# A change to a kernel

A Trainium2 kernel in raw Bass. Each change is traced through the code before it is run; then its result is given, and at the end why.

## The inputs

From the reference program:

~~~python
kernel_name = 'mk_adj_preln_d4_adj_64_9318b7'
~~~

The reference program's inputs, by name, type and shape:

~~~text
x: float32 [4096, 64]
adj: float32 [4096, 4096]
L0_gnn_t: float32 [1]
L1_gnn_W: float32 [2, 128, 64]
L2_gnn_weight: float32 [64, 64]
L2_gnn_bias: float32 [64]
L3_gnn_t: float32 [1]
L3_gnn_B: float32 [64, 64]
L3_gnn_W1: float32 [65, 256]
L3_gnn_b1: float32 [256]
L3_gnn_W2: float32 [256, 64]
L3_gnn_b2: float32 [64]
~~~

## The kernel

This version passes the check below. Parts that the changes do not touch are left out, as marked.

~~~python
from contextlib import ExitStack
import numpy as np
import concourse.bass as bass
from concourse import mybir
ALU = mybir.AluOpType
ACT = mybir.ActivationFunctionType
AX_X = mybir.AxisListType.X
F32 = mybir.dt.float32
F16 = mybir.dt.float16
BF16 = mybir.dt.bfloat16
U16 = mybir.dt.uint16
P = 128
N = 4096
D = 64
NT = N // P
W = 512
NC = N // W
TQ = 2
NQ = NT // TQ
BLK = TQ * W
CH = 4 * D
# ... lines 22 to 24 left out
L0, L1A, L1B, L2, L3 = range(5)
SWEEPS = (L0, L1A, L1B, L3)
PAIRS = NQ // 2
PAIR = 2 * BLK
def cached_pairs(c):
    return (0, 4)
CACHE_SLOT = {}
for _c in range(NC):
    for _k in cached_pairs(_c):
        for _q in (2 * _k, 2 * _k + 1):
            CACHE_SLOT[_c, _q] = len(CACHE_SLOT)
NSLOTS = len(CACHE_SLOT)
# ... lines 37 to 42 stand in the diff
SCALE = 4096.0
NEIGH = 100
BIT = 128.0
L2_UNSCALE = 2.0 ** (127 - NEIGH) / SCALE
COLS = {}
# ... lines 48 to 54 stand in the diff
def sweep_no(p, c, i=NQ - 1):
    return NQ * (NC * SWEEPS.index(p) + c) + i
def nat_no(p, c, i=0):
    return {L0: c, L1A: 8 + c, L1B: 16 + 2 * c + i, L2: 32 + 2 * c + i, L3: 48 + c}[p]
def copied_no(p, c, i=0):
    return {L0: c, L1B: 8 + 2 * c + i, L2: 24 + c, L3: 32 + c}[p]
def tr_no(p, c, i=0):
    return {L1A: c, L1B: 8 + 2 * c + i, L2: 24 + c, L3: 32 + c}[p]
TOTALS = {L1A: (1, 2, 4, 5, 7, 9, 10, 12, 13, 15), L1B: (0, 3, 6, 8, 11, 14)}
def totalled_no(p, c, b):
    first, second = (TQ * len(TOTALS[k]) for k in (L1A, L1B))
    at = TQ * TOTALS[p].index(b) + TQ
    return (first - 1) * c + at - 1 if p == L1A else (first - 1) * NC + second * c + at
def totals_block(p, b):
    return b in TOTALS.get(p, ())
def row_no(p, c):
    return {L0: c, L1B: 8 + c, L2: 16 + c, L3: 24 + c}[p]
# ... lines 72 to 81 stand in the diff
def evac_no(c, b):
    on_dve = sum(k in EVAC_DVE for k in range(NQ))
    if b in EVAC_DVE:
        return on_dve * c + EVAC_DVE.index(b)
    return (NQ - on_dve) * c + sum(k not in EVAC_DVE for k in range(b))
LATE = (8,)
HT_PE = {L1B: 5, L2: 6}
HT_ACT = {L1B: 6, L2: 7}
ROW_STAGES = {"rows": 0, "centre": 2, "variance": 3, "norm": 5, "transpose": 5, "transposed": 9, "hidden": 9,
              "tanh0": 13, "tanh1": 14, "intra": 15}
ROW_STAGES_00 = {"rows": 9, "centre": 12, "variance": 14}
ROW_STAGES_0 = {"norm": 0, "transpose": 0, "transposed": 4, "hidden": 4, "tanh0": 7, "tanh1": 8, "intra": 9}
ROW_STAGES_1 = {"rows": 2, "centre": 5, "variance": 6, "norm": 8, "transpose": 8, "transposed": 11, "hidden": 11,
                "tanh0": 14, "tanh1": 15, "intra": 15}
STAGES_L1B = {0: 1, 1: 3, 3: 7, 4: 8, 5: 10, 6: 14, 7: 15}
QUICK = {L1A: {0: 0, 1: 1, 3: 4, 4: 5, 5: 6, 6: 7, 7: 9}, L1B: {0: 0, 1: 1, 3: 4},
         L2: {3: 2, 4: 3, 5: 5, 6: 7, 7: 8, 8: 8},
# ... lines 99 to 101 left out
def stages_after(p, c, b, before, before2):
    def at_block(stages, e):
        return [(k, e) for k, at in stages.items() if at == b]
    if p != L0 and c == 0:
# ... lines 106 to 111 left out
    if p == L1B:
        return at_block({8: 2}, before2) if before2 and b == 2 else at_block(STAGES_L1B, before)
    found = []
    if b % 2 and before:
        if before2 and p == L2 and 8 + b // 2 in LATE:
# ... lines 117 to 119 left out
def early_stages(p, c, before, before2):
    if p == L3 and c == 0:
        return [(k, before2) for k in LATE]
    if p == L2 and c == 0:
        return [(8, before2), (0, before), (1, before)]
    return []
def last_stages(before):
    return [(k, before) for k in SUM_STAGES]
def sweep_steps(step, finish):
    for p in range(5):
        for c in range(NC):
            before = (p, c - 1) if c else ((p - 1, NC - 1) if p else None)
# ... lines 132 to 142 stand in the diff
    with ExitStack() as ctx:
        def sb(name, shape, dt):
            return ctx.enter_context(nc.sbuf_tensor(name, shape, dt))
        def psum(name, shape, dt):
            return ctx.enter_context(nc.psum_tensor(name, shape, dt))
        def sem(name):
            return ctx.enter_context(nc.semaphore(name))
        cache = sb("cache", [P, NSLOTS * BLK], F32)
        land = sb("land", [P, LAND, PAIR], F32)
        X = [sb(f"X{i}", [P, NT * D], F32) for i in range(2)]
        uS = sb("uS", [P, MASKS * BLK], BF16)
        wS = sb("wS", [P, WRING * BLK], F16)
# ... lines 155 to 164 stand in the diff
        xin = sb("xin", [P, CH], F32)
        zS = sb("zS", [P, CH], F32)
        tS = sb("tS", [P, CH], F32)
        hS = sb("hS", [P, CH], F32)
        sideS = sb("sideS", [P, 2 * CH], F32)
        rowsum = sb("rowsum", [P, NT], F32)
        st = sb("st", [P, 16], F32)
        var = sb("var", [P, 8], F32)
        rstd = sb("rstd", [P, 8], F32)
        power = sb("power", [P, 8], F32)
        hbias = sb("hbias", [P, 2], F32)
        def totals(c):
# ... lines 177 to 182 stand in the diff
        pro = cache[:, (late_at + 2) * BLK:(late_at + 4) * BLK]
        pro_sq = cache[:, (late_at + 4) * BLK:(late_at + 6) * BLK]
        tri_f = cache[:, (late_at + 6) * BLK:(late_at + 7) * BLK]
        pro_stats = tri_f[:, 2 * P:2 * P + 4 * NT]
        def pro_stat(k, g, n=1):
            return pro_stats[:, k * NT + g * 8:k * NT + (g + n) * 8]
        def pro_group(t, g, n=1):
# ... lines 190 to 198 stand in the diff
        swept = sem("swept")
        totalled, sums_done, rowsum_ready = sem("totalled"), sem("sums_done"), sem("rowsum_ready")
        acc_evac = sem("acc_evac")
        nat_done, nat_evac, copy_used = sem("nat_done"), sem("nat_evac"), sem("copy_used")
        tr_done, tr_evac = sem("tr_done"), sem("tr_evac")
        h_ready = sem("h_ready")
        x_first, x_ready = sem("x_first"), sem("x_ready")
        hi_rows = sem("hi_rows")
        link = sem("link")
        const_ready = sem("const_ready")
        rows_in, rows_out = sem("rows_in"), sem("rows_out")
        rows_used, rows_ready = sem("rows_used"), sem("rows_ready")
        var_ready, rstd_ready = sem("var_ready"), sem("rstd_ready")
        mean_ready, centred = sem("mean_ready"), sem("centred")
        squared, scaled = sem("squared"), sem("scaled")
        power_ready = sem("power_ready")
# ... lines 215 to 221 stand in the diff
        side_step, side_ready = sem("side_step"), sem("side_ready")
        hidden_done, hidden_ready = sem("hidden_done"), sem("hidden_ready")
        intra_done = sem("intra_done")
        def wt(name, lo=0, hi=None, rows=(0, P)):
            a, b = COLS[name]
            return wts[rows[0]:rows[1], a + lo:(b if hi is None else a + hi)]
        def tile(x, t):
            return x[:, t * D:(t + 1) * D]
        def chunk(x, c):
            return x[:, c * CH:(c + 1) * CH]
        def halves(c, lo):
            v = X[1][:, c * CH:(c + 1) * CH].bitcast(F16).rearrange("p (t w) -> p t w", w=2 * D)
            return v[:, :, lo:lo + D]
        def tile16(t):
            return X[1][:, t * D:(t + 1) * D].bitcast(F16)
        def block_of(p, c, q):
            if (c, q) in CACHE_SLOT:
                at = CACHE_SLOT[c, q]
                return cache[:, at * BLK:(at + 1) * BLK]
            at = (q % 2) * BLK
            return land[:, LOAD_NO[p, c, q // 2] % LAND, at:at + BLK]
        def wait_landed(eng, p, c, q, first=False):
            if (c, q) not in CACHE_SLOT:
                n = LOAD_NO[p, c, q // 2]
                eng.wait_ge(landed[n % LAND], 16 * (n // LAND + 1))
            elif p == L0 or first:
                i = cached_pairs(c).index(q // 2)
                eng.wait_ge(cached_in[i], 16 * (cached_before(c, i) + 1))
        def masks(b):
            return uS[:, (b % MASKS) * BLK:(b % MASKS + 1) * BLK]
        def weights(b):
            return wS[:, (b % WRING) * BLK:(b % WRING + 1) * BLK]
        def left_weights(c):
            return lowS[:, (c % 2) * W:(c % 2 + 1) * W]
        def rows_t(j):
            return rowsT[:, j * P:(j + 1) * P]
        def nat_pair(j):
            return nat[:, 0:CH].rearrange("p (k j d) -> p j k d", k=2, j=2)[:, j]
        def rows4(t):
            return t[:, 0:CH].rearrange("p (t d) -> p t d", d=D)
        def spread(col):
            return col.rearrange("p (t o) -> p t o", o=1).to_broadcast([P, col.shape[1], D])
        def over_tiles(name):
            return wt(name).rearrange("p (o d) -> p o d", o=1).to_broadcast([P, 4, D])
        def weights_out(eng, ops, c, b):
            n = NQ * c + b
            eng.wait_ge(tri_done, n + 1)
# ... lines 269 to 271 left out
            w, of = weights(n).bitcast(U16), spare[:, 2 * k:2 * k + 2, :].rearrange("p a b -> p (a b)")
            if b in EVAC_DVE:
                ops.tensor_scalar(w, of, 0.0, None, ALU.max).then_inc(w_ready_dve, 1)
            else:
                ops.activation(w, of, ACT.Relu).then_inc(w_ready, 1)
        block = ctx.enter_context(nc.Block())
        @block.sync
        def _(sp):
            sp.dma_start(x_all, x_in).then_inc(x_in_s, 16)
            sp.dma_start(wts[:, :], wts_in).then_inc(wts_in_s, 16)
            sp.dma_start(tri_f[:, 0:2 * P], tri_in).then_inc(tri_in_s, 16)
            tile_counts = counts_d.rearrange("c (t k) w -> c t k w", k=2)
            def counts_for(g):
                if g < MASKS // 2:
                    sp.wait_ge(sums_done, 2 * g + 2)
                else:
                    sp.wait_ge(tri_done, 2 * (g - MASKS // 2) + 2)
                c, k = g // PAIRS, g % PAIRS
                at = (2 * k) % MASKS * BLK
# ... lines 291 to 321 stand in the diff
                            i = cached_pairs(c).index(k)
                            at = CACHE_SLOT[c, 2 * k]
                            if at >= late_at:
                                sp.wait_ge(swept, sweep_no(L0, 0) + 1)
                                sp.wait_ge(const_ready, 1)
                            if c:
                                sp.wait_ge(cached_in[i], 16 * cached_before(c, i))
                            sp.dma_start(cache[:, at * BLK:(at + 2) * BLK], rows).then_inc(cached_in[i], 16)
                        continue
                    n = LOAD_NO[p, c, k]
                    if n >= LAND:
                        pp, pc, pk = LOADS[n - LAND]
                        if pp != L2:
                            sp.wait_ge(swept, sweep_no(pp, pc, 2 * pk + 1) + 1)
                        if pp in (L0, L2):
                            sp.wait_ge(u_ready, mask_no(pp, pc, 2 * pk + 1) + 1)
                        for pq in (2 * pk, 2 * pk + 1):
# ... lines 339 to 344 stand in the diff
        @block.gpsimd
        def _(pool):
            def inverse_root(number, ntile, out=rstd, of=var):
                pool.wait_ge(var_ready, number + 1)
                nc.gpsimd.tensor_tensor(out[:, 0:ntile], of[:, 0:ntile], power[:, 0:ntile], ALU.pow)\
                    .then_inc(rstd_ready, 1)
            def layernorm(p, c):
                m = row_no(p, c)
                pool.wait_ge(rows_centred, m + 1)
                nc.gpsimd.tensor_tensor(hS[:, :], tS[:, :], tS[:, :], ALU.mult).then_inc(rows_squared, 1)
                inverse_root(norm_no(p, c), 4)
                pool.wait_ge(rstd_ready, norm_no(p, c) + 1)
                nc.gpsimd.tensor_tensor(rows4(tS), rows4(tS), spread(rstd[:, 0:4]), ALU.mult).then_inc(rows_scaled, 1)
            def side(c):
                out = sideS[:, (c % 2) * CH:(c % 2 + 1) * CH]
                if c >= 2:
                    pool.wait_ge(copy_used, copied_no(L3, c - 1))
                pool.wait_ge(nat_evac, nat_no(L2, c, 1) + 1)
                pool.wait_ge(rows_in, (row_no(L3, c) + 1) * 16)
                pool.wait_ge(rowsum_ready, c + 1)
                nc.gpsimd.tensor_tensor(rows4(out), rows4(chunk(X[0], c)), spread(rowsum[:, c * 4:(c + 1) * 4]),
                                        ALU.mult).then_inc(side_step, 1)
                pool.wait_ge(side_step, 2 * c + 1)
                nc.gpsimd.tensor_tensor(out, out, xin[:, :], ALU.add).then_inc(side_step, 1)
                pool.wait_ge(side_step, 2 * c + 2)
                nc.gpsimd.tensor_tensor(rows4(out), rows4(out), over_tiles("b2"), ALU.add).then_inc(side_ready, 1)
            def split_rows(c):
                hi, lo = halves(c, 0), halves(c, D)
                pool.wait_ge(nat_evac, nat_no(L1B, c, 1) + 1)
# ... lines 374 to 393 stand in the diff
                elif before and before[0] in (L0, L1B, L2):
# ... lines 395 to 402 stand in the diff
            nc.gpsimd.memset(power[:, :], -0.5).then_inc(power_ready, 1)
            pool.wait_ge(power_ready, 1)
            inverse_root(0, 8)
            pool.wait_ge(mean_ready, 1)
            for g in range(1, PRO_GROUPS):
                z, t = (pro_group(a, g).rearrange("p (t d) -> p t d", d=D) for a in (x_all, pro))
# ... lines 409 to 414 stand in the diff
            def xin_read(p, c):
                if p == L0:
                    act.wait_ge(rows_used, c + 1)
                elif p == L3:
                    act.wait_ge(side_ready, c + 1)
                else:
                    act.wait_ge(copy_used, copied_no(p, c, 0) + 1)
            def rows_transposed():
                nc.scalar.activation(rowsT[:, :], tr[:, 0:2 * P], ACT.Copy).then_inc(tr_evac, 1)
            def epilogue(at, e):
                p, c = e
                if at == ("rows" if p == L3 else 0) and p in rows_from:
                    if c:
                        xin_read(p, c - 1)
                    elif p != L0:
                        xin_read({L1B: L0, L2: L1B, L3: L2}[p], NC - 1)
                    act.dma_start(xin[:, :], chunk(rows_from[p], c)).then_inc(rows_in, 16)
                if at == 0 and p in (L1A, L1B):
# ... lines 433 to 436 left out
                if at == {L2: 0, L3: "sums"}.get(p, 1):
                    if p == L2:
                        act.wait_ge(weighed, c + 1)
                    elif p == L3:
# ... lines 441 to 446 left out
                    if p == L2:
                        last = nc.scalar.activation(accS[:, :], accA[:, c % 2, :], ACT.Copy, scale=L2_UNSCALE)
                    else:
                        last = nc.scalar.activation(accS[:, :], accA[:, c % 2, :], ACT.Copy)
                    last.then_inc(acc_evac, 1)
                if at == {L2: 2, L3: "summed"}.get(p, 3):
                    n = nat_no(p, c, 0)
                    act.wait_ge(nat_done, n + 1)
                    if p == L1A:
                        nc.scalar.activation(chunk(X[0], c), nat[:, 0:CH], ACT.Tanh).then_inc(nat_evac, 1)
                    else:
                        if copied_no(p, c):
                            act.wait_ge(copy_used, copied_no(p, c))
                        nc.scalar.activation(natS[:, :], nat[:, 0:CH],
                                             ACT.Tanh if p == L1B else ACT.Copy).then_inc(nat_evac, 1)
                if at == ("transposed" if p == L3 else HT_ACT.get(p, None)):
                    act.wait_ge(tr_done, tr_no(p, c, 1 if p == L1B else 0) + 1)
                    rows_transposed()
                if at == 8 and p in (L1B, L2):
                    act.wait_ge(nat_done, nat_no(p, c, 1) + 1)
                    if p == L1B:
                        act.wait_ge(copy_used, copied_no(p, c, 1))
                        nc.scalar.activation(natS[:, :], nat[:, 0:CH], ACT.Copy, scale=SCALE).then_inc(nat_evac, 1)
                    else:
                        nc.scalar.activation(chunk(X[0], c), nat[:, 0:CH], ACT.Copy).then_inc(nat_evac, 1)
                if p == L3 and at in ("tanh0", "tanh1"):
# ... lines 473 to 476 left out
                    nc.scalar.activation(hidS[:, h * W:(h + 1) * W].rearrange("p (k w) -> p k w", k=2),
                                         spare[:, 2 * h:2 * h + 2, 0:W // 2], ACT.Tanh,
                                         bias=hbias[:, h:h + 1]).then_inc(hidden_ready, 1)
                if at == ("store" if p == L3 else 7) and p in rows_to:
                    if p in (L1B, L3):
                        act.wait_ge(copy_used, copied_no(p, c, 0) + 1)
                    else:
                        act.wait_ge(rows_ready, (c if p == L0 else NC + c) + 1)
                    act.dma_start(chunk(rows_to[p], c), zS[:, :]).then_inc(rows_out, 16)
                if p == L0 and at == 4:
                    act.wait_ge(counted, NQ * (c + 1))
                    if c:
                        act.wait_ge(count_ready, c)
                    nc.scalar.activation(upperS, spare[D:P, c % 2, :], ACT.Copy).then_inc(count_half, 1)
# ... lines 491 to 496 stand in the diff
            def step(p, c, before, before2):
                for k, e in early_stages(p, c, before, before2):
                    epilogue(k, e)
                for b in range(NQ):
                    main(p, c, b)
                    for k, e in stages_after(p, c, b, before, before2):
                        epilogue(k, e)
            def finish(before):
                for k, e in last_stages(before):
                    epilogue(k, e)
                act.wait_ge(rows_out, 16 * 4 * NC)
# ... lines 508 to 510 left out
            for g in range(1, PRO_GROUPS):
                act.wait_ge(scaled, g)
                nc.scalar.activation(pro_group(X[0], g), pro_group(pro, g), ACT.Relu, scale=float(np.sqrt(D)))\
# ... lines 514 to 516 left out
        def _(dve):
# ... lines 518 to 525 left out
            def centre(z, t, ntile):
                zv, tv = (a.rearrange("p (t d) -> p t d", d=D) for a in (z, t))
                L(nc.vector.tensor_reduce(st[:, 0:ntile], zv, AX_X, ALU.add))
# ... lines 529 to 539 left out
            def norm_rows(p, c, to):
                dve.wait_ge(rows_scaled, row_no(p, c) + 1)
                nc.vector.tensor_scalar(to, tS[:, :], 0.0, float(np.sqrt(D)), ALU.max, ALU.mult).then_inc(h_ready, 1)
            def epilogue(at, e):
# ... lines 544 to 554 left out
                if p == L0:
                    here = chunk(X[0], c)
                    if at == 3:
# ... lines 558 to 560 left out
                        nc.vector.tensor_tensor(tS[:, :], here, natS[:, :], ALU.mult).then_inc(copy_used, 1)
                        dve.wait_ge(copy_used, copied_no(L0, c) + 1)
                        L(nc.vector.tensor_reduce(st[:, 0:4], rows4(tS), AX_X, ALU.add))
                    if at == 4:
                        L(nc.vector.tensor_scalar(st[:, 8:12], st[:, 0:4], -0.01, 1.0, ALU.mult, ALU.add))
                        rows_in_sbuf()
                        rows_written()
                        nc.vector.scalar_tensor_tensor(out=tS[:, :], in0=here, scalar=-0.1,
                                                       in1=xin[:, :], op0=ALU.mult, op1=ALU.add).then_inc(rows_used, 1)
                        dve.wait_ge(rows_used, k + 1)
                        nc.vector.tensor_tensor(rows4(zS), rows4(tS), spread(st[:, 8:12]), ALU.add)\
# ... lines 572 to 574 left out
                        centre_rows(zS[:, :])
                    if at == 6:
                        variance_rows(p, c)
                    if at == 7:
                        norm_rows(p, c, chunk(X[1], c))
                        dve.wait_ge(count_half, c + 1)
# ... lines 581 to 586 stand in the diff
                        dve.wait_ge(sums_done, c + 1)
                        nc.vector.tensor_scalar(rowsum[:, c * 4:(c + 1) * 4], sums_p, -1.0, None, ALU.mult)\
                            .then_inc(rowsum_ready, 1)
                    if at == 3:
                        sums_in()
                        rows_in_sbuf()
                        rows_written()
                        new = zS if p == L1B else tS
                        nc.vector.tensor_tensor(new[:, :], xin[:, :], natS[:, :], ALU.add).then_inc(copy_used, 1)
                        dve.wait_ge(copy_used, copied_no(p, c, 0) + 1)
                        if p == L2:
                            nc.vector.tensor_tensor(rows4(zS), rows4(tS), over_tiles("bias"), ALU.add)\
                                .then_inc(rows_ready, 1)
                            dve.wait_ge(rows_ready, NC + c + 1)
# ... lines 601 to 605 left out
                else:
                    side = sideS[:, (c % 2) * CH:(c % 2 + 1) * CH]
# ... lines 608 to 615 left out
                    if at == "result":
# ... lines 617 to 619 left out
                        nc.vector.tensor_tensor(zS[:, :], side, natS[:, :], ALU.add).then_inc(copy_used, 1)
            def main(p, c, b):
                if totals_block(p, b):
                    wait_landed(dve, p, c, b, first=True)
                    of, total = block_of(p, c, b), totals(c)
                    if p == L1A and b == TOTALS[L1A][0]:
                        if c == 0:
                            dve.wait_ge(counted, NQ * NC)
                        nc.vector.tensor_tensor(total, of[:, 0:W], of[:, W:BLK], ALU.add).then_inc(totalled, 1)
                    else:
                        for i in range(TQ):
# ... lines 631 to 649 stand in the diff
                    main(p, c, b)
                    for k, e in stages_after(p, c, b, before, before2):
                        epilogue(k, e)
            def finish(before):
                for k, e in last_stages(before):
                    epilogue(k, e)
# ... lines 656 to 658 left out
            L(nc.vector.tensor_tensor(s0, t, t, ALU.mult))
            variance(s0, 8)
            L(nc.vector.tensor_reduce(pro_stat(0, 1, PRO_GROUPS - 1),
                                      pro_group(x_all, 1, PRO_GROUPS - 1).rearrange("p (t d) -> p t d", d=D), AX_X,
                                      ALU.add))
            nc.vector.tensor_scalar(pro_stat(1, 1, PRO_GROUPS - 1), pro_stat(0, 1, PRO_GROUPS - 1), -1.0 / D, None,
                                    ALU.mult).then_inc(mean_ready, 1)
            dve.wait_ge(rstd_ready, 1)
            tv = t.rearrange("p (t d) -> p t d", d=D)
            L(nc.vector.tensor_tensor(tv, tv, spread(rstd[:, 0:8]), ALU.mult))
            nc.vector.tensor_scalar(pro_group(X[0], 0), t, 0.0, float(np.sqrt(D)), ALU.max, ALU.mult).then_inc(x_first, 1)
            for g in range(1, PRO_GROUPS):
                dve.wait_ge(squared, g)
                L(nc.vector.tensor_reduce(pro_stat(0, g), pro_group(pro_sq, g).rearrange("p (t d) -> p t d", d=D), AX_X,
                                          ALU.add))
                nc.vector.tensor_scalar(pro_stat(2, g), pro_stat(0, g), D * EPS, None, ALU.add).then_inc(var_ready, 1)
            for g in range(1, PRO_GROUPS):
                t = pro_group(pro, g).rearrange("p (t d) -> p t d", d=D)
                dve.wait_ge(rstd_ready, g + 1)
                nc.vector.tensor_tensor(t, t, spread(pro_stat(3, g)), ALU.mult).then_inc(scaled, 1)
# ... lines 679 to 682 left out
            nc.vector.scalar_tensor_tensor(out=hbias[:, :], in0=wt("w1t"), scalar=wt("t"), in1=wt("b1"),
                                           op0=ALU.mult, op1=ALU.add).then_inc(const_ready, 1)
            sweep_steps(step, finish)
        @block.tensor
        def _(pe):
# ... lines 688 to 693 left out
            def transposed(of):
                for j in (0, 2, 1, 3):
                    half = (j // 2) * D
                    last = nc.tensor.matmul(tr[half:half + D, (j % 2) * P:(j % 2 + 1) * P], of(j), wt("ident"),
                                            start=True, stop=True)
                last.then_inc(tr_done, 1)
            def epilogue(at, e):
                p, c = e
                if at == 0 and p in (L1A, L1B):
                    tr_free(tr_no(p, c, 0))
# ... lines 704 to 709 stand in the diff
                        for j in range(2):
                            nc.tensor.matmul(nat_pair(j), rows_t(j), wt(f"wx{k}"), start=(j == 0), stop=False)
                    pe.wait_ge(acc_evac, NC * p + c + 1)
                    if p in (L1A, L1B):
                        for j in range(4):
                            last = nc.tensor.matmul(nat[:, j * D:(j + 1) * D], accS[:, j * P:(j + 1) * P],
                                                    wt(f"wagg{k}"), start=False, stop=(j == 3))
                    else:
                        for j in range(4):
# ... lines 719 to 732 stand in the diff
                    transposed(lambda j: tile(hS, j))
                if at == {L1B: 6, L2: 8}.get(p):
                    nat_free(nat_no(p, c, 1))
                    pe.wait_ge(tr_evac, tr_no(p, c, 1 if p == L1B else 0) + 1)
                    for j in range(2):
                        last = nc.tensor.matmul(nat_pair(j), rows_t(j), wt("l2w" if p == L1B else "bT"),
                                                start=True, stop=True)
                    last.then_inc(nat_done, 1)
                if at == "hidden":
# ... lines 742 to 744 left out
                    for h in range(2):
                        for k in range(2):
                            half = (k * D, (k + 1) * D)
                            last = nc.tensor.matmul(spare[:, 2 * h + k, 0:W // 2], wt("w1", h * P, (h + 1) * P, half),
                                                    rowsT[half[0]:half[1], :], start=True, stop=True)
                    last.then_inc(hidden_done, 1)
                if at == "intra":
                    pe.wait_ge(hidden_ready, 2 * c + 2)
                    for h in range(2):
                        last = nc.tensor.matmul(accA[h * D:(h + 1) * D, c % 2, :], wt("w2", h * D, (h + 1) * D),
                                                hidS[:, h * W:(h + 1) * W], start=False, stop=True)
                    last.then_inc(intra_done, 1)
            def rows_ready_for(p, part):
                if p == L0:
# ... lines 759 to 762 left out
                elif p == L1A:
                    pe.wait_ge(h_ready, row_no(L0, part) + 1)
                else:
                    pe.wait_ge(nat_evac, (nat_no(L1A, part) if p == L1B else nat_no(L2, part, 1)) + 1)
            def main(p, c, b, before):
# ... lines 768 to 778 left out
                for k in range(TQ):
                    last = nc.tensor.matmul(accA[k * D:(k + 1) * D, c % 2, :], tile(X[p % 2], TQ * b + k),
                                            of[:, k * W:(k + 1) * W], start=(b == 0), stop=(b == NQ - 1 and p != L3))
                last.then_inc(swept, 1)
                if p == L0 and b:
                    count(c, b - 1)
                elif p == L0 and c:
                    count(c - 1, NQ - 1)
            def count(c, b):
                pe.wait_ge(u_ready, mask_no(L0, c, b) + 1)
                if b == 0 and c >= 2:
                    pe.wait_ge(count_ready, c - 1)
                for k in range(TQ):
                    t = TQ * b + k
                    last = nc.tensor.matmul(spare[k * D:(k + 1) * D, c % 2, :], later[:, 2 * (NT - t):2 * (2 * NT - t)],
                                            masks(b)[:, k * W:(k + 1) * W], start=(b == 0), stop=(b == NQ - 1))
                last.then_inc(counted, 1)
            def weights_ready(n):
                c, b = n // NQ, n % NQ
                pe.wait_ge(w_ready_dve if b in EVAC_DVE else w_ready, evac_no(c, b) + 1)
            def triangle(c, b):
                n, g = NQ * c + b, PAIRS * c + b // 2
                pe.wait_ge(u_ready, mask_no(L2, c, b) + 1)
                pe.wait_ge(counts_in[g % (MASKS // 2)], 16 * (g // (MASKS // 2) + 1))
                if n >= 2:
                    weights_ready(n - 2)
                for k in range(TQ):
                    last = nc.tensor.matmul(spare[:, 2 * (b % 2) + k, :], triA[:, :], masks(b)[:, k * W:(k + 1) * W],
                                            start=True, stop=True)
                last.then_inc(tri_done, 1)
            def weigh(c, b):
                n = NQ * c + b
                weights_ready(n)
                if c == 0 and b % 2 == 0:
                    pe.wait_ge(copy_used, copied_no(L1B, b // 2, 1) + 1)
                for k in range(TQ):
                    last = nc.tensor.matmul(accA[:, c % 2, :], tile16(TQ * b + k),
                                            weights(n)[:, k * W:(k + 1) * W].bitcast(BF16),
# ... lines 817 to 825 stand in the diff
                for k, e in early_stages(p, c, before, before2):
                    epilogue(k, e)
# ... lines 828 to 837 stand in the diff
                    for pair in (14, 15):
                        weigh(before[1], pair)
                for b in range(NQ):
                    main(p, c, b, before)
                    for k, e in stages_after(p, c, b, before, before2):
# ... lines 843 to 848 left out
def kernel(x, adj, L0_gnn_t, L1_gnn_W, L2_gnn_weight, L2_gnn_bias, L3_gnn_t, L3_gnn_B, L3_gnn_W1,
           L3_gnn_b1, L3_gnn_W2, L3_gnn_b2):
    import concourse.bacc as bacc
    from concourse.bass_utils import run_bass_kernel_spmd
    def host(a):
        return np.asarray(a)
# ... lines 855 to 860 stand in the diff
        wts[0:a.shape[0], lo:hi] = a
    def put_twice(name, a):
        lo, hi = COLS[name]
        for h in range(2):
            wts[h * D:(h + 1) * D, lo:hi] = a
    def put_diagonal(name, a):
        lo, hi = COLS[name]
        for h in range(2):
            wts[h * D:(h + 1) * D, lo + h * D:lo + (h + 1) * D] = a
    for k in range(2):
        put_twice(f"wagg{k}", host(L1_gnn_W)[k, 0:D])
        put_diagonal(f"wx{k}", host(L1_gnn_W)[k, D:2 * D])
    put_diagonal("l2w", host(L2_gnn_weight))
    put_diagonal("bT", host(L3_gnn_B).T)
    put_twice("w1", host(L3_gnn_W1)[0:D])
    put("w2", host(L3_gnn_W2).reshape(2, P, D).transpose(1, 0, 2).reshape(P, 2 * D))
    put("w1t", host(L3_gnn_W1)[D].reshape(2, P).T)
    put("b1", host(L3_gnn_b1).reshape(2, P).T)
    put("t", np.broadcast_to(host(L3_gnn_t).reshape(1, 1), (P, 1)))
    put("bias", np.broadcast_to(host(L2_gnn_bias).reshape(1, D), (P, D)))
    put("b2", np.broadcast_to(host(L3_gnn_b2).reshape(1, D), (P, D)))
    put("ident", np.eye(P, dtype=np.float32))
# ... lines 883 to 897 stand in the diff
    gnn_kernel(nc, *args, out)
    r = run_bass_kernel_spmd(nc, [arrays], core_ids=[0])
    got = r.results[0]["out_rows"]
    return np.ascontiguousarray(got.reshape(P, NT, D).transpose(1, 0, 2)).reshape(N, D)
~~~

## The check

Each version is built for the chip and then run in the instruction-level simulator with its race detector on. The run must end, and the outputs must be finite and agree with the reference within bounds. A version can fail by a data race, a semaphore race, a deadlock, NaN or inf, wrong values, a read of memory that it has not written, or a refusal by the build. The simulator fills memory that was never written with NaN and refuses most reads of bytes that still belong to an earlier tile.

## Change 1, to the kernel above

~~~diff
--- before.py
+++ after.py
@@ -37,6 +37,10 @@
 MOST_CACHED = max(len(cached_pairs(_c)) for _c in range(NC))
 def cached_before(c, i):
     return sum(len(cached_pairs(k)) > i for k in range(c))
+L0_LOADS = [(c, k) for c in range(NC) for k in range(PAIRS)]
+for _k in cached_pairs(1):
+    L0_LOADS.remove((1, _k))
+    L0_LOADS.insert(L0_LOADS.index((0, 6)), (1, _k))
 LAND = 4
 LOADS = [(p, c, k) for p in range(5) for c in range(NC) for k in range(PAIRS) if (c, 2 * k) not in CACHE_SLOT]
 LOAD_NO = {what: i for i, what in enumerate(LOADS)}
@@ -48,7 +52,7 @@
 _at = 0
 for _name, _n in (("wagg0", D), ("wx0", P), ("wagg1", D), ("wx1", P), ("l2w", P), ("bT", P), ("w1", 256),
                   ("w2", 2 * D), ("w1t", 2), ("b1", 2), ("t", 1), ("bias", D), ("b2", D),
-                  ("ident", P), ("join", D), ("ones", 1)):
+                  ("ident", P), ("join", D), ("ones", 1), ("full", 1)):
     COLS[_name] = (_at, _at + _n)
     _at += _n
 NCOLS = _at
@@ -72,10 +76,11 @@
 def norm_no(p, c):
     return PRO_GROUPS + row_no(p, c)
 MASKS = 8
+LEAD = 4
 AHEAD = 3
 WRING = 4
 EVAC_DVE = (4, 12)
-EVAC_LAG = 3
+EVAC_LAG = 1
 LAST = P - 1
 def mask_no(p, c, b):
     return (0 if p == L0 else NQ * NC) + NQ * c + b
@@ -132,11 +137,11 @@
             before2 = (p, c - 2) if c > 1 else ((p - 1, NC - 2) if p and c == 0 else None)
             step(p, c, before, before2)
     finish((L3, NC - 1))
-def gnn_kernel(nc, x_in, adj_in, wts_in, tri_in, out):
+def gnn_kernel(nc, x_in, adj_in, left_in_d, wts_in, tri_in, out):
     x1_d = nc.dram_tensor("x1_rows", (P, NT * D), F32, kind="Internal").ap()
     x2_d = nc.dram_tensor("x2_rows", (P, NT * D), F32, kind="Internal").ap()
     x3_d = nc.dram_tensor("x3_rows", (P, NT * D), F32, kind="Internal").ap()
-    left_d = nc.dram_tensor("left_rows", (1, NT * P), F16, kind="Internal").ap()
+    left_d = nc.dram_tensor("left_weights", (NC, 2 * NT, W), U16, kind="Internal").ap()
     counts_d = nc.dram_tensor("counts", (NC, 2 * NT, W), BF16, kind="Internal").ap()
     rows_from = {L0: x_in, L1B: x1_d, L2: x2_d, L3: x3_d}
     rows_to = {L0: x1_d, L1B: x2_d, L2: x3_d, L3: out}
@@ -155,10 +160,8 @@
         wts = sb("wts", [P, NCOLS], F32)
         triA = sb("triA", [P, P], BF16)
         later = sb("later", [P, 4 * NT], BF16)
-        loS = sb("loS", [NT, P], F16)
-        loadjS = sb("loadjS", [NT, W], F32)
-        locntS = sb("locntS", [NT, W], BF16)
-        lowS = sb("lowS", [NT, 2 * W], U16)
+        loS = sb("loS", [2 * NT, P], F16)
+        lowS = sb("lowS", [2 * NT, 2 * W], U16)
         accS = sb("accS", [P, W], F32)
         rowsT = sb("rowsT", [P, 2 * P], F32)
         natS = sb("natS", [P, CH], F32)
@@ -177,6 +180,9 @@
             return uS[:, :].bitcast(F32)[:, c * W:(c + 1) * W]
         upperS = wS[0:D, :].bitcast(F32)[:, 0:W]
         countS = wS[0:D, :].bitcast(BF16)[:, 2 * W:3 * W]
+        loadjS = wS[0:D, :].bitcast(F32)[:, 2 * W:3 * W]
+        lolaterS = wS[0:D, :].bitcast(BF16)[:, 3 * W:4 * W]
+        loweightS = wS[0:D, :].bitcast(U16)[:, 6 * W:7 * W]
         hidS = uS[:, :].bitcast(F32)[:, 0:2 * W]
         late_at = NSLOTS - 8
         x_all = cache[:, late_at * BLK:(late_at + 2) * BLK]
@@ -190,9 +196,9 @@
             return t[:, g * 8 * D:(g + n) * 8 * D]
         accA = psum("accA", [P, 2, W], F32)
         spare = psum("spare", [P, 4, W], F32)
-        sums_p = spare[:, 0, 0:4]
         nat = psum("nat", [P, W], F32)
         tr = psum("tr", [P, W], F32)
+        sums_p = nat[:, CH:CH + 4]
         landed = [sem(f"landed{i}") for i in range(LAND)]
         cached_in = [sem(f"cached_in{i}") for i in range(MOST_CACHED)]
         wts_in_s, tri_in_s, x_in_s = sem("wts_in"), sem("tri_in"), sem("x_in")
@@ -215,7 +221,9 @@
         u_ready = sem("u_ready")
         counted, count_half, count_ready, counts_out = sem("counted"), sem("count_half"), sem("count_ready"), sem("counts_out")
         counts_in = [sem(f"counts_in{i}") for i in range(MASKS // 2)]
-        left_in, left_rows, left_step, left_ready = sem("left_in"), sem("left_rows"), sem("left_step"), sem("left_ready")
+        left_adj, left_later, left_made, left_out = sem("left_adj"), sem("left_later"), sem("left_made"), sem("left_out")
+        left_in = [sem(f"left_in{i}") for i in range(2)]
+        left_rows, cleared = sem("left_rows"), sem("cleared")
         tri_done = sem("tri_done")
         w_ready, w_ready_dve, w_used, weighed = sem("w_ready"), sem("w_ready_dve"), sem("w_used"), sem("weighed")
         rows_centred, rows_squared, rows_scaled = sem("rows_centred"), sem("rows_squared"), sem("rows_scaled")
@@ -291,31 +299,42 @@
                 sp.dma_start(uS[LAST:P, at:at + 2 * BLK].rearrange("o (t w) -> o t w", w=W),
                              tile_counts[c, 4 * k:4 * k + 4, 0].rearrange("(o t) w -> o t w", o=1))\
                     .then_inc(counts_in[g % (MASKS // 2)], 16)
+            def left_adjacency(c):
+                if c:
+                    sp.wait_ge(left_later, c)
+                else:
+                    sp.wait_ge(cleared, 1)
+                sp.dma_start(loadjS[1:2 * NT:2, :], left_in_d[:, c * W:(c + 1) * W]).then_inc(left_adj, 16)
             def left_over(c):
-                if c:
-                    sp.wait_ge(left_ready, c)
-                rows = adj_in.rearrange("(b p) (t w) -> p b t w", p=P, t=2 * TQ)
-                for k in range(PAIRS):
-                    sp.dma_start(loadjS[4 * k:4 * k + 4, :], rows[LAST, c * PAIRS + k]).then_inc(left_in, 16)
-                sp.dma_start(locntS[:, :], tile_counts[c, :, 1]).then_inc(left_in, 16)
+                if c >= 2:
+                    sp.wait_ge(weighed, c - 1)
+                sp.dma_start(left_weights(c), left_d[c]).then_inc(left_in[c % 2], 16)
+            def left_rows_of(c):
+                sp.wait_ge(cleared, 1)
+                sp.wait_ge(copy_used, copied_no(L1B, c, 1) + 1)
+                for t in range(4 * c, 4 * c + 4):
+                    sp.dma_start(loS[2 * t + 1:2 * t + 2, :], tile16(t)[LAST:P, :]).then_inc(left_rows, 16)
             def after_masks(g):
                 for i in range(counts_to[0], min(g + AHEAD, PAIRS * NC - 1) + 1):
                     counts_for(i)
                     counts_to[0] = i + 1
-                if g % PAIRS == 3 and g // PAIRS + 1 < NC:
+                if g % PAIRS == 3 and 1 < g // PAIRS + 1 < NC:
                     left_over(g // PAIRS + 1)
-                if g == 6:
-                    sp.wait_ge(copy_used, copied_no(L1B, NC - 1, 1) + 1)
-                    sp.dma_start(left_d, X[1][LAST:P, :].bitcast(F16)).then_inc(left_rows, 16)
-                    sp.wait_ge(left_rows, 16)
-                    sp.dma_start(loS[:, :], left_d.rearrange("o (t w) -> (o t) w", w=2 * D)).then_inc(left_rows, 16)
+                if g in (2, 6):
+                    left_rows_of(NC - 2 if g == 2 else NC - 1)
             counts_to = [0]
             def step(p, c, before, before2):
                 if p == L2 and c == 0:
                     sp.wait_ge(counts_out, 16 * NC)
+                    sp.wait_ge(left_out, 16 * NC)
                     left_over(0)
+                    left_over(1)
                     after_masks(0)
-                for k in range(PAIRS):
+                if p == L1B and c >= 2:
+                    left_rows_of(c - 2)
+                if (p, c) == (L1A, 0):
+                    left_adjacency(NC - 1)
+                for c, k in [(c, k) for k in range(PAIRS)] if p != L0 else L0_LOADS[c * PAIRS:(c + 1) * PAIRS]:
                     rows = adj_in[(c * PAIRS + k) * P:(c * PAIRS + k + 1) * P, :]
                     if (c, 2 * k) in CACHE_SLOT:
                         if p == L0:
@@ -339,6 +358,8 @@
                             if totals_block(pp, pq):
                                 sp.wait_ge(totalled, totalled_no(pp, pc, pq))
                     sp.dma_start(land[:, n % LAND, :], rows).then_inc(landed[n % LAND], 16)
+                    if p == L0 and k == 5 and c:
+                        left_adjacency(c - 1)
                     if n >= LAND and pp == L2:
                         after_masks(PAIRS * pc + pk)
             sweep_steps(step, lambda before: None)
@@ -374,20 +395,7 @@
                 nc.gpsimd.tensor_copy(hi, rows4(natS)).then_inc(hi_rows, 1)
                 pool.wait_ge(hi_rows, c + 1)
                 nc.gpsimd.tensor_tensor(lo, rows4(natS), hi, ALU.subtract).then_inc(copy_used, 1)
-            def left_over(c):
-                w = left_weights(c)
-                pool.wait_ge(left_in, 16 * (PAIRS + 1) * (c + 1))
-                if c >= 2:
-                    pool.wait_ge(weighed, c - 1)
-                nc.gpsimd.tensor_scalar(loadjS[:, :], loadjS[:, :], 0.0, -NEIGH * BIT, ALU.is_equal, ALU.mult)\
-                    .then_inc(left_step, 1)
-                pool.wait_ge(left_step, 2 * c + 1)
-                nc.gpsimd.tensor_tensor(loadjS[:, :], loadjS[:, :], locntS[:, :], ALU.subtract).then_inc(left_step, 1)
-                pool.wait_ge(left_step, 2 * c + 2)
-                nc.gpsimd.tensor_scalar(w, loadjS[:, :], NEIGH * BIT, 0.0, ALU.add, ALU.max).then_inc(left_ready, 1)
             def step(p, c, before, before2):
-                if p == L2 and c == 0:
-                    left_over(0)
                 if p == L3 and c == 1:
                     layernorm(L3, 0)
                     side(0)
@@ -395,8 +403,6 @@
                     layernorm(*before)
                     if before[0] == L1B:
                         split_rows(before[1])
-                if p == L2 and c + 1 < NC:
-                    left_over(c + 1)
                 if p == L3 and c:
                     layernorm(p, c)
                     side(c)
@@ -409,6 +415,8 @@
                 nc.gpsimd.tensor_tensor(t, z, spread(pro_stat(1, g)), ALU.add).then_inc(centred, 1)
             for g in range(1, PRO_GROUPS):
                 inverse_root(g, 8, pro_stat(3, g), pro_stat(2, g))
+            nc.gpsimd.memset(loS[:, :], 0.0)
+            nc.gpsimd.memset(loadjS, 0.0).then_inc(cleared, 1)
             sweep_steps(step, lambda before: None)
         @block.scalar
         def _(act):
@@ -491,6 +499,13 @@
                 if p == L0 and at == 7:
                     act.wait_ge(count_ready, c + 1)
                     act.dma_start(counts_d[c], countS).then_inc(counts_out, 16)
+                    act.wait_ge(left_later, c + 1)
+                    if c:
+                        act.wait_ge(left_out, 16 * c)
+                    nc.scalar.activation(loweightS, lolaterS, ACT.Relu, bias=wt("full", rows=(0, D)),
+                                         scale=-BIT * BIT).then_inc(left_made, 1)
+                    act.wait_ge(left_made, c + 1)
+                    act.dma_start(left_d[c], loweightS).then_inc(left_out, 16)
             def main(p, c, b):
                 if p == L2 and b not in EVAC_DVE:
                     weights_out(act, nc.scalar, c, b)
@@ -581,6 +596,12 @@
                         if c:
                             dve.wait_ge(counts_out, 16 * c)
                         nc.vector.tensor_tensor(countS, upperS, spare[0:D, c % 2, :], ALU.add).then_inc(count_ready, 1)
+                        dve.wait_ge(left_adj, 16 * (c + 1))
+                        dve.wait_ge(count_ready, c + 1)
+                        if c:
+                            dve.wait_ge(left_made, c)
+                        nc.vector.scalar_tensor_tensor(out=lolaterS, in0=loadjS, scalar=0.0, in1=countS,
+                                                       op0=ALU.is_equal, op1=ALU.max).then_inc(left_later, 1)
                 elif p in (L1B, L2):
                     at = at - 1 if p == L2 else at
                     if at == 3 and p == L1B:
@@ -631,19 +652,26 @@
                             dve.wait_ge(totalled, totalled_no(p, c, b) - TQ + i)
                             nc.vector.tensor_tensor(total, total, of[:, i * W:(i + 1) * W], ALU.add)\
                                 .then_inc(totalled, 1)
-                if p in (L0, L2):
-                    n = NQ * c + b
-                    wait_landed(dve, p, c, b)
-                    if n >= MASKS:
-                        dve.wait_ge(counted if p == L0 else tri_done, n - MASKS + 1)
-                    elif p == L2:
-                        dve.wait_ge(sums_done, b + 1)
-                    rows = P if p == L0 else LAST
-                    nc.vector.tensor_scalar(masks(b)[0:rows, :], block_of(p, c, b)[0:rows, :], 0.0, None, ALU.not_equal)\
-                        .then_inc(u_ready, 1)
+                if p == L0:
+                    mask(p, c, b)
+                if p == L2 and NQ * c + b + LEAD < NQ * NC:
+                    mask(p, (NQ * c + b + LEAD) // NQ, (b + LEAD) % NQ)
                 if p == L2 and b - EVAC_LAG in EVAC_DVE:
                     weights_out(dve, nc.vector, c, b - EVAC_LAG)
+            def mask(p, c, b):
+                n = NQ * c + b
+                wait_landed(dve, p, c, b)
+                if n >= MASKS:
+                    dve.wait_ge(counted if p == L0 else tri_done, n - MASKS + 1)
+                elif p == L2:
+                    dve.wait_ge(sums_done, b + 1)
+                rows = P if p == L0 else LAST
+                nc.vector.tensor_scalar(masks(b)[0:rows, :], block_of(p, c, b)[0:rows, :], 0.0, None, ALU.not_equal)\
+                    .then_inc(u_ready, 1)
             def step(p, c, before, before2):
+                if p == L2 and c == 0:
+                    for b in range(LEAD):
+                        mask(p, c, b)
                 for k, e in early_stages(p, c, before, before2):
                     epilogue(k, e)
                 for b in range(NQ):
@@ -704,6 +732,14 @@
                     transposed(lambda j: tile(X[p % 2], 4 * c + j))
                 if at == ("sums" if p == L3 else 1):
                     nat_free(nat_no(p, c, 0))
+                    if p == L1B:
+                        pe.wait_ge(totalled, totalled_no(L1B, c, TOTALS[L1B][-1]))
+                        if c:
+                            pe.wait_ge(rowsum_ready, c)
+                        for j in range(4):
+                            last = nc.tensor.matmul(sums_p[:, j:j + 1], totals(c)[:, j * P:(j + 1) * P], wt("ones"),
+                                                    start=True, stop=True)
+                        last.then_inc(sums_done, 1)
                     if p in (L1A, L1B):
                         pe.wait_ge(tr_evac, tr_no(p, c, 0) + 1)
                         k = 0 if p == L1A else 1
@@ -719,14 +755,6 @@
                             last = nc.tensor.matmul(nat[:, j * D:(j + 1) * D], accS[:, j * P:(j + 1) * P],
                                                     wt("join"), start=True, stop=True)
                     last.then_inc(nat_done, 1)
-                    if p == L1B:
-                        pe.wait_ge(totalled, totalled_no(L1B, c, TOTALS[L1B][-1]))
-                        if c:
-                            pe.wait_ge(rowsum_ready, c)
-                        for j in range(4):
-                            last = nc.tensor.matmul(sums_p[:, j:j + 1], totals(c)[:, j * P:(j + 1) * P], wt("ones"),
-                                                    start=True, stop=True)
-                        last.then_inc(sums_done, 1)
                 if at == ("transpose" if p == L3 else HT_PE.get(p, None)):
                     tr_free(tr_no(p, c, 1 if p == L1B else 0))
                     pe.wait_ge(h_ready, row_no(p, c) + 1)
@@ -817,9 +845,9 @@
                                             start=(b == 0 and k == 0), stop=False)
                 last.then_inc(w_used, 1)
                 if b == NQ - 1:
-                    pe.wait_ge(left_ready, c + 1)
+                    pe.wait_ge(left_in[c % 2], 16 * (c // 2 + 1))
                     if c == 0:
-                        pe.wait_ge(left_rows, 32)
+                        pe.wait_ge(left_rows, 16 * NT)
                     nc.tensor.matmul(accA[:, c % 2, :], loS[:, :], left_weights(c).bitcast(BF16),
                                      start=False, stop=True).then_inc(weighed, 1)
             def step(p, c, before, before2):
@@ -828,10 +856,8 @@
                 s = NC * p + c
                 if p == L1A and c == 0:
                     count(NC - 1, NQ - 1)
-                if p == L1B and c == 0:
+                if p == L2 and c == 0:
                     pe.wait_ge(count_ready, NC)
-                if p == L2 and c == 0:
-                    pe.wait_ge(rowsum_ready, NC)
                 if s >= 2:
                     pe.wait_ge(acc_evac, s - 1)
                 if p == L3 and c == 0:
@@ -855,6 +881,7 @@
     x_rows = np.ascontiguousarray(host(x).reshape(NT, P, D).transpose(1, 0, 2)).reshape(P, NT * D)
     blocks = np.ascontiguousarray(host(adj).reshape(NC, W, PAIRS, 2 * TQ, P).transpose(0, 2, 4, 3, 1))
     blocks = blocks.reshape(NC * PAIRS * P, PAIR)
+    left = np.ascontiguousarray(host(adj)[:, LAST::P].T)
     wts = np.zeros((P, NCOLS), np.float32)
     def put(name, a):
         lo, hi = COLS[name]
@@ -883,15 +910,16 @@
     eye = np.eye(D, dtype=np.float32)
     put("join", np.concatenate([eye, eye], 0))
     put("ones", np.ones((P, 1), np.float32))
+    put("full", np.full((P, 1), NEIGH * BIT, np.float32))
     i, j = np.arange(P)[:, None], np.arange(P)[None, :]
     tri = np.zeros((P, 2 * P), np.float32)
     tri[:, 0:P] = np.where(i > j, -BIT, np.where(i == j, NEIGH * BIT, 0.0))
     tri[:, LAST] = 0.0
     tri[:, P:P + 2 * NT:2] = 1.0
-    tri[:, P + 1:P + 2 * NT:2] = BIT
+    tri[:, P + 1:P + 2 * NT:2] = 1.0 / BIT
     tri[LAST, P + 2 * NT] = 1.0
     nc = bacc.Bacc("TRN2", target_bir_lowering=False, num_devices=1, dynamic_dma_scratch_size=SCRATCH)
-    arrays = {"x_rows": x_rows, "adj_blocks": blocks, "weights": wts, "triangles": tri}
+    arrays = {"x_rows": x_rows, "adj_blocks": blocks, "adj_left": left, "weights": wts, "triangles": tri}
     args = [nc.dram_tensor(n, a.shape, mybir.dt.from_np(a.dtype), kind="ExternalInput").ap()
             for n, a in arrays.items()]
     out = nc.dram_tensor("out_rows", (P, NT * D), F32, kind="ExternalOutput").ap()
~~~

### Trace

1. The diff, in order.
   - `L0_LOADS`: load order in sweep L0.
   - Column "full" in `wts`; `LEAD = 4`; `EVAC_LAG` 3 to 1.
   - New input `left_in_d`; `left_d` becomes (8, 64, 512) U16.
   - `loS` and `lowS` grow to 64 partitions; `loadjS`, `lolaterS`, `loweightS` alias `wS`.
   - `sums_p` moves from bank `spare[0]` to `nat[:, 256:260]`.
   - New semaphores `left_adj`, `left_later`, `left_made`, `left_out`, `left_in[2]`, `cleared`.
   - SP gets new DMAs; Pool loses `left_over` and gains two memsets; ACT and DVE make the left weights at L0 stage 7.
   - DVE masks run four blocks ahead in L2.
   - PE issues the sums before the nat matmuls; its `count_ready` wait moves to L2 and `rowsum_ready, NC` goes.
   - The host writes 1/BIT in the odd `later` columns.

2. Do the `wS` aliases overlap? In bytes: `upperS` 0-2048, `countS` 2048-3072, `lolaterS` 3072-4096, `loadjS` 4096-6144, `loweightS` 6144-7168 of 8192. They are disjoint. The weight ring takes them over in L2. SP waits `left_out, 16 * NC` before `after_masks(0)`, PE's triangle waits `counts_in`, and ACT/DVE wait `tri_done`. That orders the last readers before the first ring write.

3. Values. Odd rows of `countS` hold count/128, exact in BF16 to count 256. `lolaterS` is max(adj==0, count/128). ACT gives relu(12800 - 16384*x): 12800 - 128*count for a neighbour, 0 when adj is 0, the old formula. Even rows of `loadjS` are memset to 0, so x >= 1 and the weight is 0; even rows of `loS` are 0 as well. Host `left` is [32, 4096], and each slice [32, 512] fits `loadjS[1:64:2]`. Bias `wt("full", rows=(0, D))` is [64,1] in SBUF; ACT reads it after `left_later`, which follows the DVE `hbias` read of `wts`.

4. L0 loads. The list starts (0,0)..(0,5),(1,0),(1,4), then (0,6),(0,7),(1,1)... The non-cached order is unchanged, so `LOAD_NO` still fits. `left_adjacency(c-1)` is issued at (c,5) for c = 1..7, and `left_adjacency(7)` at L1A. At (1,5) SP waits `cleared`, which depends only on the prologue. At (c,5) it waits `left_later >= c-1`, an increment DVE makes from loads already issued. DVE needs `left_adj` 16(c+1), and each DMA waits for the previous reader. No cycle.

5. Countersteps. `left_made` c is awaited before `lolaterS` is overwritten, `left_out` 16c before `loweightS` is overwritten, `counts_out` before `countS` is. The two Pool memsets precede the strided DMA through `cleared`; each Pool core takes instructions in order, so the second completing covers the first.

6. Does `left_rows_of(c - 2)` at the head of L1B step c deadlock? It waits for `split_rows(c-2)`, which needs ACT stage 8 after b=2 of step c. ACT first does stage 0 after b=1, needing PE's transpose after blocks 0 and 1. Those come from cached pair 0, not from a held-back load. Pool's layernorm belongs to step c-1. It stalls prefetch but moves on. Final count: 32 DMAs, 512 = `16 * NT`.

7. L2 start. DVE masks 0..3 first; block 2 needs pair 1, which SP issues after `after_masks(0)`, which waits `sums_done` up to 8. PE's sums for (L1B,7) run in its early stages and need `rowsum_ready` 7 and `totalled`, both made in L1B. They do not need the masks. Mask 7, in main b=3, waits `sums_done` 8 too; same source. `weights_out` for 4 at b=5 follows mask 9 (cached pair 4); for 12 at b=13 it follows mask 17 (cached pair 0). Neither mask waits on a load.

8. `left_over(c)`, c >= 2, waits `weighed >= c-1`, so `lowS` half c%2 has been consumed. `left_in[c % 2]` target 16*(c//2+1): c=0 16, c=2 32, c=7 64. At most one DMA per semaphore is in flight.

9. Who touches bank `nat` around `sums_p`? PE, stage 1 of (L1B, c): `nat_free`, four matmuls into `nat[:, 256:260]` with `sums_done`, then, in the same stage, `nat_pair(j)` matmuls and the `wagg` matmuls into `nat[:, 0:256]`, ending in `nat_done`. The start flag of `nat_pair(0)` clears bits, not the sums' bytes, so the values survive.

10. What orders DVE's read? At stage 3 it does `dve.wait_ge(sums_done, c + 1)` and then reads `sums_p`; `sums_in()` comes only afterwards. Take c=2 in step 3: PE reaches `sums_done` 3 and goes on to `tr_evac` and the nat matmuls. DVE's earlier waits in that step are landings and `totalled` for blocks 0, 3, 6. The landing of pair 3 comes from a load held on `swept` of the previous sweep's pair 7, before PE's stage 1. Nothing carries the completion of the nat matmuls to DVE. The read of bank `nat`, all four quadrants, is therefore unordered against PE writes to the same bank and quadrants.

11. The same read against ACT: ACT reads `nat[:, 0:CH]` at stage 3 after `nat_done`, and DVE holds no wait on `nat_evac` before `sums_p`. That pair is unordered as well. The Trainium skill's PSUM page says two engines in one bank and quadrant collide at any column, reads against reads included, and that the guard must be by bank. Previously `sums_p` lay in `spare` bank 0, idle in L1B apart from the sums themselves.

12. Does the next write to the bank close it? The second matmul (L1B, c, 1) follows `h_ready` from DVE, hence follows the read; the next sums wait `rowsum_ready`. Only the first nat group and its evacuation are open. In time DVE usually arrives later (after b=7 against PE's b=3), so a check by actual overlap alone might see nothing.

13. Weighing. The left-weight path, lead masks, load order and deadlock suspicions close. The open place is DVE's `sums_p` read in bank `nat` with only `sums_done` before it, while PE writes and ACT reads that bank. It recurs for every c of L1B. The forecast is a bank conflict reported as a race, with real doubt because the bytes are disjoint and the usual timing separates them.

Verdict before the run: it fails with a data race (chance of passing: 45 in 100).

### Result

The version failed with a data race.

~~~text
PsumBankConflict: PSUM bank conflict (core 0): DVE READ(nat) and the earlier PE WRITE(nat) both use PSUM bank 6, partitions 0-31, and nothing orders them: the earlier instruction is PE instruction #934 and engine DVE is only synchronized with PE instructions through #928.
Prior Instruction I-5644 :  PE Matmult out=[dt.float32@nat_set+192:[[512, 128], [1, 64]]] in=[dt.float32@wts_set+192:[[1351, 128], [1, 64]], dt.float32@accS_set+384:[[512, 128], [1, 128]]] start_tensor_calc=False stop_tensor_calc=True tile_size=(128, 128) tile_position=(0, 0)  update:S[nat_done]++1
Current Instruction I-3275 : DVE TensorScalarPtr wait:S[sums_done]>=1 out=[dt.float32@rowsum_set:[[32, 128], [1, 4]]] in=[dt.float32@nat_set+256:[[512, 128], [1, 4]], -1] op0=AluOpType.mult reverse0=False op1=AluOpType.bypass reverse1=False apply_transpose=False is_tensor_scalar_addr=False is_scalar_tensor_tensor=False is_tensor_tensor_scan=False negate_second_output=False  update:S[rowsum_ready]++1
~~~

## Trying a fix

Steps 10 and 11 found this. PE #934 is the final `wagg1` matmul, into `nat[:, 192:256]`; DVE I-3275 reads `nat[:, 256:260]` after `sums_done` 1, so c=0. Bank 6 is `nat`. The read must follow that group and ACT's evacuation, which `nat_evac` signals.

~~~diff
--- before.py
+++ after.py
@@ -607,4 +607,5 @@
                     if at == 3 and p == L1B:
                         dve.wait_ge(sums_done, c + 1)
+                        dve.wait_ge(nat_evac, nat_no(p, c, 0) + 1)
                         nc.vector.tensor_scalar(rowsum[:, c * 4:(c + 1) * 4], sums_p, -1.0, None, ALU.mult)\
                             .then_inc(rowsum_ready, 1)
~~~

ACT increments `nat_evac` only after `nat_done`, so the read follows both users of the bank for every c. The second nat group still waits `h_ready`, made after the read. PE needs only `rowsum_ready` c, from the previous column, before this group, and DVE needs `natS` next anyway, so no new cycle appears. The risk is another fault in L2, such as the shorter `EVAC_LAG` or the reused rings, that this early stop hid. Chance of passing: 83 in 100.

The patched version passed the check.

The pass confirms the placement of the `nat_evac` wait and meets the feared L2 fault nowhere in this run; the patched version was not run on a chip. The patch cures the fault, giving up only the chance to make `rowsum` before ACT's evacuation. "PE needs only `rowsum_ready` c" is too narrow: the printed lines also wait for `totalled`, `tr_evac` and `acc_evac`. That `h_ready` follows the read rests on left-out lines.

## Why change 1 failed

The deciding rule is the Trainium skill's PSUM page: guard by bank and quadrant, whichever columns are touched. Before the change the same early read was safe because `sums_p` lay in `spare` bank 0, where PE's only L1B writes were the sums.

A chip has no such order either: an overlap raises `PSUM_COLLISION` and can return wrong sums. Whether the usual timing overlaps was not run.

The trace in hindsight. The forecast of the trace was right; steps 9, 10 and 11 decided it.

Step 10 is false in "the previous sweep's pair 7". Six pairs per chunk use `land` (1, 2, 3, 5, 6, 7) and `LAND` is 4, so the load of pair 3 waits for pair 6 of the previous chunk. That still precedes PE's stage 1, so the finding holds.

Step 11's pair, DVE's read against ACT's, is not in the message; the patched version orders it too. The result settles step 12's doubt: the checker needs missing order, not overlap in time. Steps 6 and 10 rested partly on left-out epilogue lines.

To carry over. When a PSUM result moves into a bank that other instructions also use, check that its reader is ordered, before or after, against every access by another engine to the same bank and quadrants. The semaphore of its own bytes orders it only after the writes that made them and whatever came before those.
